# A change to a kernel

A Trainium2 kernel in raw Bass. Each change is traced through the code before it is run; then its result is given, and at the end why.

## The inputs

From the reference program:

~~~python
kernel_name = 'mk_dlrm_tower_d1_rec_r8_1f0086'
~~~

The reference program's inputs, by name, type and shape:

~~~text
r_bottom_output: float32 [2048, 128]
ids: int32 [2048, 26]
tbl_0: float32 [1000, 128]
tbl_1: float32 [1250, 128]
tbl_2: float32 [1250, 128]
tbl_3: float32 [1250, 128]
tbl_4: float32 [1250, 128]
tbl_5: float32 [1250, 128]
tbl_6: float32 [12500, 128]
tbl_7: float32 [1250, 128]
tbl_8: float32 [12500, 128]
tbl_9: float32 [12500, 128]
tbl_10: float32 [125000, 128]
tbl_11: float32 [12500, 128]
tbl_12: float32 [1250, 128]
tbl_13: float32 [1250, 128]
tbl_14: float32 [1250, 128]
tbl_15: float32 [12500, 128]
tbl_16: float32 [1250, 128]
tbl_17: float32 [12500, 128]
tbl_18: float32 [12500, 128]
tbl_19: float32 [1250, 128]
tbl_20: float32 [1000, 128]
tbl_21: float32 [1000, 128]
tbl_22: float32 [12500, 128]
tbl_23: float32 [1250, 128]
tbl_24: float32 [1250, 128]
tbl_25: float32 [1000, 128]
W_top1: float32 [479, 512]
b_top1: float32 [512]
W_top2: float32 [512, 256]
b_top2: float32 [256]
W_top3: float32 [256, 1]
~~~

## The kernel

This version passes the check below.

~~~python
import concourse.bass as bass
from concourse import mybir
from contextlib import ExitStack
BATCH = 2048
D = 128
N_TABLES = 26
N_FEAT = N_TABLES + 1
P = 128
TILES = BATCH // P
PAIR = 2
STEPS = TILES // PAIR
MB = PAIR * P
ROWS_PER_BLOCK = 125
ONE_HOT = {0: 1000, 20: 1000, 21: 1000, 25: 1000, 1: 1250, 2: 1250}
OH = list(ONE_HOT)
OH_BLOCKS = [ONE_HOT[f] // ROWS_PER_BLOCK for f in OH]
MAX_BLOCKS = max(OH_BLOCKS)
OH_AT = [sum(OH_BLOCKS[:m]) for m in range(len(OH))]
BLOCK_KINDS = sorted(set(OH_BLOCKS))
GATHERED = [f for f in range(N_TABLES) if f not in ONE_HOT]
SLOTS = [-1] + GATHERED + OH
N_ROWS = 1 + len(GATHERED)
GROUP = 4
GROUPS = -(-N_ROWS // GROUP)
FPAD = 28
QUAD = 32
HALF = N_FEAT // 2
ROWS_PER_K = 9
KT = N_FEAT // ROWS_PER_K
KP = ROWS_PER_K * HALF
TROW = N_FEAT + HALF
H1, H2 = 512, 256
NT1, NT2 = H1 // P, H2 // P
AHEAD = [("A", m) for m in range(5)]
READ_AFTER = {1: [5]}
RING_T0 = [e for j in range(GROUPS) for e in [("T", 0, j)] + [("A", m) for m in READ_AFTER.get(j, [])]]
EARLY_T1 = GROUPS - 1
RING = (RING_T0 + [("T", 1, j) for j in range(EARLY_T1)] + [("P", 0)]
        + [("T", 1, j) for j in range(EARLY_T1, GROUPS)] + AHEAD[:1] + [("P", 1)] + AHEAD[1:])
ENTRIES = len(RING)
BANKS = 3
PASSES = STEPS + 1
assert ENTRIES == PAIR * GROUPS + PAIR + len(OH)
def group_features(j):
    return range(j * GROUP, min((j + 1) * GROUP, N_ROWS))
def group_gathers(j):
    return [f for f in group_features(j) if f > 0]
def bank_of(entry):
    return RING.index(entry) % BANKS
def filled(step, entry, last=False):
    if last and entry == ("P", 1):
        return filled(step, entry) - 1
    if isinstance(step, int) and step == 0 and entry in AHEAD:
        return AHEAD.index(entry) + 1
    body = step - 1 if entry in AHEAD else step
    return len(AHEAD) + ENTRIES * body + RING.index(entry) + 1
def freed(body, entry):
    i = RING.index(entry)
    before = i - BANKS
    if before < 0:
        if isinstance(body, int) and body == 0:
            return max([n + 1 for n, e in enumerate(AHEAD) if bank_of(e) == i], default=0)
        before = max(k for k in range(ENTRIES) if k % BANKS == i) - ENTRIES
    return len(AHEAD) + ENTRIES * body + before + 1
def dlrm_tower(nc, bottom, ids, oh_ids, tables, oh_tables, row_ids, w1_pairs, w1_bottom, b1, w2, b2, w3, y):
    fp32, fp32r = mybir.dt.float32, mybir.dt.float32r
    ACT = mybir.ActivationFunctionType
    ALU = mybir.AluOpType
    ctx = ExitStack()
    with ctx:
        def sb(name, shape, dt=fp32):
            return ctx.enter_context(nc.sbuf_tensor(name, shape, dt))
        def ps(name, shape):
            return ctx.enter_context(nc.psum_tensor(name, shape, fp32))
        def sem(name):
            return ctx.enter_context(nc.semaphore(name))
        NG = len(GATHERED)
        ids_sb = sb("ids_sb", [P, PAIR, NG], mybir.dt.uint32)
        emb = sb("emb", [P, PAIR, N_ROWS, D])
        embT = sb("embT", [D, PAIR, P, FPAD])
        gramT = sb("gramT", [P, PAIR, N_FEAT + 1, TROW])
        pairs = sb("pairs", [P, PAIR, KT * KP])
        pairsT = sb("pairsT", [KP, KT, PAIR, P])
        w1z_sb = sb("w1z_sb", [KP, KT, H1])
        w1b_sb = sb("w1b_sb", [D, H1])
        w2_sb = sb("w2_sb", [P, NT1, H2])
        w3_sb = sb("w3_sb", [P, NT2])
        b1_sb = sb("b1_sb", [P, NT1])
        b2_sb = sb("b2_sb", [P, NT2])
        h1_sb = sb("h1_sb", [P, NT1, MB])
        h2_sb = sb("h2_sb", [P, NT2, MB])
        y_sb = sb("y_sb", [1, STEPS, MB])
        ident = sb("ident", [P, P])
        oh_ids_sb = gramT[0:len(OH), :, :, :].rearrange("f s g c -> f (s g c)")[:, 0:BATCH].bitcast(mybir.dt.int32)
        oh_ids_f = sb("oh_ids_f", [len(OH), STEPS, MB], fp32r)
        pick = sb("pick", [len(OH), len(OH), ROWS_PER_BLOCK], fp32r)
        row_ids_sb = sb("row_ids_sb", [ROWS_PER_BLOCK, len(BLOCK_KINDS), MAX_BLOCKS])
        staged = [sb(f"staged{i}", [ROWS_PER_BLOCK, MAX_BLOCKS, D]) for i in range(2)]
        table_hi = sb("table_hi", [ROWS_PER_BLOCK, sum(OH_BLOCKS), D], fp32r)
        table_lo = sb("table_lo", [ROWS_PER_BLOCK, sum(OH_BLOCKS), D], fp32r)
        onehot = [sb(f"onehot{i}", [ROWS_PER_BLOCK, MAX_BLOCKS, MB], fp32r) for i in range(2)]
        ring = [ps(f"ring{i}", [P, GROUP, P]) for i in range(BANKS)]
        gram_ps = ps("gram_ps", [P, QUAD, QUAD])
        id_ps = ps("id_ps", [P, 512])
        mlp_ps = [ps(f"mlp_ps{i}", [P, 512]) for i in range(2)]
        s_ids = [sem(f"ids_loaded_{s}") for s in range(PAIR)]
        s_bot = [sem(f"bottom_loaded_{s}") for s in range(PAIR)]
        s_const = sem("row_ids_loaded")
        s_tab = [sem(f"table_staged_{i}") for i in range(2)]
        s_w = sem("weights_loaded")
        s_id0 = sem("ident_zeroed")
        s_ident = sem("ident_ready")
        s_gz = sem("gram_psum_zeroed")
        s_emb = [[sem(f"gathered_{s}_{j}") for j in range(GROUPS)] for s in range(PAIR)]
        s_pick = sem("pick_and_ids_ready")
        s_hi = sem("table_hi_ready")
        s_lo = sem("table_lo_ready")
        s_bc = sem("ids_broadcast")
        s_oh = sem("onehot_ready")
        s_fill = sem("ring_filled")
        s_free = sem("ring_copied_out")
        s_gram = sem("gram_done")
        s_gT = sem("gram_transposed")
        s_wrap = sem("gram_wrapped")
        s_pack = sem("pairs_packed")
        s_m1 = sem("h1_products")
        s_h1 = sem("h1_ready")
        s_m2 = sem("h2_products")
        s_h2 = sem("h2_ready")
        s_m3 = sem("y_product")
        s_y = sem("y_ready")
        s_out = sem("y_stored")
        def nth(step, m):
            return len(OH) * step + m + 1
        block = ctx.enter_context(nc.Block())
        @block.sync
        def _(sp):
            def load_tile(step, slot):
                t = step * PAIR + slot
                sp.dma_start(ids_sb[:, slot, :], ids[:, bass.ds(t, 1), :].rearrange("p t f -> p (t f)")).then_inc(s_ids[slot], 16)
                sp.dma_start(emb[:, slot, 0, :], bottom[bass.ds(t * P, P), :]).then_inc(s_bot[slot], 16)
            load_tile(0, 0)
            sp.dma_start(oh_ids_sb, oh_ids).then_inc(s_const, 16)
            sp.dma_start(row_ids_sb[:, :, :], row_ids).then_inc(s_const, 16)
            for m, n in enumerate(OH_BLOCKS):
                if m >= 2:
                    sp.wait_ge(s_hi, m - 1)
                    sp.wait_ge(s_lo, m - 1)
                sp.dma_start(staged[m % 2][:, 0:n, :], oh_tables[m].rearrange("(p n) d -> p n d", n=n)).then_inc(s_tab[m % 2], 16)
                if m == 0:
                    load_tile(0, 1)
            sp.dma_start(w1z_sb[:, :, :], w1_pairs.rearrange("(k p) n -> p k n", p=KP)).then_inc(s_w, 16)
            sp.dma_start(w1b_sb[:, :], w1_bottom).then_inc(s_w, 16)
            sp.dma_start(w2_sb[:, :, :], w2.rearrange("(k p) n -> p k n", p=P)).then_inc(s_w, 16)
            sp.dma_start(w3_sb[:, :], w3).then_inc(s_w, 16)
            sp.dma_start(b1_sb[:, :], b1).then_inc(s_w, 16)
            sp.dma_start(b2_sb[:, :], b2).then_inc(s_w, 16)
            with sp.Fori(1, STEPS) as step:
                for slot in range(PAIR):
                    sp.wait_ge(s_fill, filled(step - 1, ("T", slot, GROUPS - 1)))
                    load_tile(step, slot)
            sp.wait_ge(s_y, PASSES)
            sp.dma_start(y.rearrange("b o -> o b"), y_sb[:, :, :].rearrange("o s m -> o (s m)")).then_inc(s_out, 16)
            sp.wait_ge(s_out, 16)
        @block.gpsimd
        def _(pool):
            pool.memset(ident[:, :], 0.0).then_inc(s_id0, 1)
            pool.wait_ge(s_id0, 1)
            pool.affine_select(out=ident[:, :], in_=ident[:, :], compare_op=ALU.not_equal, fill=1.0,
                               base=0, pattern=[[-1, P]], channel_multiplier=1).then_inc(s_ident, 1)
            def gather(step, slot, wait):
                pool.wait_ge(s_ids[slot], 16 * (step + 1))
                for j in range(GROUPS):
                    if wait:
                        pool.wait_ge(s_fill, filled(step - 1, ("T", slot, j)))
                        pool.nop(nofuse=True)
                    for f in group_gathers(j):
                        pool.indirect_dma_start(
                            out=emb[:, slot, f, :], out_offset=None, in_=tables[f - 1],
                            in_offset=bass.IndirectOffsetOnAxis(ap=ids_sb[:, slot, f - 1:f], axis=0),
                        ).then_inc(s_emb[slot][j], 16)
            for slot in range(PAIR):
                gather(0, slot, False)
            with pool.Fori(1, STEPS) as step:
                for slot in range(PAIR):
                    gather(step, slot, True)
        @block.tensor
        def _(pe):
            def wait_bank(body, entry):
                n = freed(body, entry)
                if not (isinstance(n, int) and n == 0):
                    pe.wait_ge(s_free, n)
            def broadcast_ids(step, m):
                if not (isinstance(step, int) and nth(step, m) == 1):
                    pe.wait_ge(s_oh, nth(step, m) - 1)
                    pe.nop(nofuse=True)
                pe.matmul(id_ps[0:ROWS_PER_BLOCK, 0:MB], pick[:, m, :],
                          oh_ids_f[:, bass.ds(step, 1), :].rearrange("f s m -> f (s m)"),
                          start=True, stop=True).then_inc(s_bc, 1)
            def read_table(step, body, m, first=False):
                entry = ("A", m)
                pe.wait_ge(s_oh, nth(step, m))
                if first:
                    pe.wait_ge(s_lo, m + 1)
                    pe.wait_ge(s_hi, m + 1)
                if body is not None:
                    wait_bank(body, entry)
                out = ring[bank_of(entry)][:, 0:PAIR, :].rearrange("p s b -> p (s b)")
                n = OH_BLOCKS[m]
                for b in range(n):
                    for part in (table_hi, table_lo):
                        last = pe.matmul(out, part[:, OH_AT[m] + b, :], onehot[m % 2][:, b, :],
                                         start=(b == 0 and part is table_hi), stop=(b == n - 1 and part is table_lo))
                last.then_inc(s_fill, 1)
            def transpose_group(step, slot, j, first):
                entry = ("T", slot, j)
                if j == 0:
                    pe.wait_ge(s_bot[slot], 16 * (step + 1))
                pe.wait_ge(s_emb[slot][j], 16 * len(group_gathers(j)) * (step + 1))
                wait_bank(step, entry)
                for i, f in enumerate(group_features(j)):
                    last = pe.transpose(ring[bank_of(entry)][:, i, :], emb[:, slot, f, :], ident[:, :])
                last.then_inc(s_fill, 1)
            def gram(step, slot, first):
                pe.wait_ge(s_free, filled(step, RING_T0[-1] if slot == 0 else ("T", 1, GROUPS - 1)))
                if first and slot == 0:
                    pe.wait_ge(s_gz, 1)
                else:
                    pe.wait_ge(s_gT, step * PAIR + slot)
                for q in range(QUAD):
                    for s in range(P // QUAD):
                        e = embT[:, slot, s * QUAD + q, 0:N_FEAT]
                        last = pe.matmul(gram_ps[s * QUAD:s * QUAD + N_FEAT, q, 0:N_FEAT], e, e,
                                         start=True, stop=True)
                last.then_inc(s_gram, 1)
            def transpose_pairs(step, slot):
                entry = ("P", slot)
                pe.wait_ge(s_pack, step * PAIR + slot + 1)
                wait_bank(step, entry)
                for k in range(KT):
                    last = pe.transpose(ring[bank_of(entry)][0:KP, k, :], pairs[:, slot, k * KP:(k + 1) * KP], ident[:, :])
                last.then_inc(s_fill, 1)
            def h1_products(p, n, tiles):
                if n >= 2:
                    pe.wait_ge(s_h1, p * NT1 + n - 1)
                out = mlp_ps[n % 2][:, 0:P * len(tiles)]
                at = slice(tiles[0], tiles[-1] + 1)
                for k in range(KT):
                    pe.matmul(out, w1z_sb[:, k, n * P:(n + 1) * P],
                              pairsT[:, k, at, :].rearrange("p s b -> p (s b)"), start=(k == 0), stop=False)
                pe.matmul(out, w1b_sb[:, n * P:(n + 1) * P], embT[:, at, :, 0],
                          start=False, stop=True).then_inc(s_m1, 1)
            def h2_products(p, n, tiles):
                pe.wait_ge(s_h1, (p + 1) * NT1)
                for k in range(NT1):
                    last = pe.matmul(mlp_ps[n][:, 0:P * len(tiles)], w2_sb[:, k, n * P:(n + 1) * P],
                                     h1_sb[:, k, 0:P * len(tiles)], start=(k == 0), stop=(k == NT1 - 1))
                last.then_inc(s_m2, 1)
            def y_product(p, tiles):
                pe.wait_ge(s_h2, (p + 1) * NT2)
                for k in range(NT2):
                    last = pe.matmul(mlp_ps[0][0:1, 0:P * len(tiles)], w3_sb[:, k:k + 1],
                                     h2_sb[:, k, 0:P * len(tiles)], start=(k == 0), stop=(k == NT2 - 1))
                last.then_inc(s_m3, 1)
            def mlp(p, tile):
                pe.wait_ge(s_y, p)
                for n in range(NT1):
                    h1_products(p, n, [tile])
                for n in range(NT2):
                    h2_products(p, n, [tile])
                y_product(p, [tile])
            def read_ahead(step, m):
                broadcast_ids(step + 1, m + 1)
                read_table(step + 1, step, m)
            both = [0, 1]
            def first_tile(step, first, last):
                for entry in RING_T0:
                    if entry[0] == "T":
                        transpose_group(step, 0, entry[2], first)
                    else:
                        if entry[1] + 1 < len(OH):
                            broadcast_ids(step, entry[1] + 1)
                        read_table(step, step, entry[1], first)
                if not last:
                    broadcast_ids(step + 1, 0)
                if not first:
                    h2_products(step - 1, 1, both)
                gram(step, 0, first)
            def step_of(step, first):
                first_tile(step, first, False)
                for j in range(EARLY_T1):
                    transpose_group(step, 1, j, first)
                transpose_pairs(step, 0)
                for j in range(EARLY_T1, GROUPS):
                    transpose_group(step, 1, j, first)
                if not first:
                    y_product(step - 1, both)
                gram(step, 1, first)
                read_ahead(step, 0)
                transpose_pairs(step, 1)
                read_ahead(step, 1)
                pe.wait_ge(s_free, filled(step, ("P", 1)))
                if first:
                    pe.wait_ge(s_w, 16 * 6)
                else:
                    pe.wait_ge(s_y, step)
                h1_products(step, 0, both)
                h1_products(step, 1, both)
                read_ahead(step, 2)
                h1_products(step, 2, both)
                h1_products(step, 3, both)
                read_ahead(step, 3)
                h2_products(step, 0, both)
                read_ahead(step, 4)
            def last_step(step):
                first_tile(step, False, True)
                for j in range(EARLY_T1):
                    transpose_group(step, 1, j, False)
                transpose_pairs(step, 0)
                y_product(step - 1, both)
                pe.wait_ge(s_free, filled(step, ("P", 0)))
                mlp(step, 0)
                for j in range(EARLY_T1, GROUPS):
                    transpose_group(step, 1, j, False)
                gram(step, 1, False)
                transpose_pairs(step, 1)
                pe.wait_ge(s_free, filled(step, ("P", 1), True))
                mlp(step + 1, 1)
            pe.wait_ge(s_pick, 2)
            pe.wait_ge(s_ident, 1)
            broadcast_ids(0, 0)
            for m in range(len(AHEAD)):
                broadcast_ids(0, m + 1)
                read_table(0, None, m, True)
            step_of(0, True)
            with pe.Fori(1, STEPS - 1) as step:
                step_of(step, False)
            last_step(STEPS - 1)
        @block.scalar
        def _(act):
            def copy_out(step, entry, last=False):
                act.wait_ge(s_fill, filled(step, entry, last))
                bank = ring[bank_of(entry)]
                if entry[0] == "A":
                    out, src = embT[:, :, :, N_ROWS + entry[1]], bank[:, 0:PAIR, :]
                elif entry[0] == "T":
                    n = len(group_features(entry[2]))
                    at = entry[2] * GROUP
                    out, src = embT[:, entry[1], :, at:at + n], bank[:, 0:n, :].rearrange("p f b -> p b f")
                else:
                    out, src = pairsT[:, :, entry[1], :], bank[0:KP, 0:KT, :]
                nc.scalar.copy(out, src).then_inc(s_free, 1)
            def pack_pairs(step, slot):
                t = step * PAIR + slot
                act.wait_ge(s_gT, t + 1)
                nc.scalar.copy(gramT[:, slot, HALF + 1:N_FEAT, N_FEAT:TROW],
                               gramT[:, slot, HALF + 1:N_FEAT, 0:HALF]).then_inc(s_wrap, 1)
                act.wait_ge(s_wrap, t + 1)
                skew = gramT[:, slot, :, :].rearrange("p g f -> p (g f)")[:, 1:1 + N_FEAT * (TROW + 1)]
                nc.scalar.copy(pairs[:, slot, :].rearrange("p (g c) -> p g c", c=HALF),
                               skew.rearrange("p (g c) -> p g c", c=TROW + 1)[:, :, 0:HALF]).then_inc(s_pack, 1)
            def h1_relu(p, n, tiles):
                act.wait_ge(s_m1, p * NT1 + n + 1)
                nc.scalar.activation(h1_sb[:, n, 0:P * len(tiles)], mlp_ps[n % 2][:, 0:P * len(tiles)], ACT.Relu,
                                     bias=b1_sb[:, n:n + 1]).then_inc(s_h1, 1)
            def h2_relu(p, n, tiles):
                act.wait_ge(s_m2, p * NT2 + n + 1)
                nc.scalar.activation(h2_sb[:, n, 0:P * len(tiles)], mlp_ps[n][:, 0:P * len(tiles)], ACT.Relu,
                                     bias=b2_sb[:, n:n + 1]).then_inc(s_h2, 1)
            def y_out(p, out):
                act.wait_ge(s_m3, p + 1)
                nc.scalar.copy(out, mlp_ps[0][0:1, 0:out.shape[1]]).then_inc(s_y, 1)
            def mlp(p, step, tile):
                for n in range(NT1):
                    h1_relu(p, n, [tile])
                for n in range(NT2):
                    h2_relu(p, n, [tile])
                y_out(p, y_sb[:, step, tile * P:(tile + 1) * P])
            both = [0, 1]
            def y_out_step(step):
                y_out(step, y_sb[:, bass.ds(step, 1), :].rearrange("o s m -> o (s m)"))
            def first_tile(step, first):
                for entry in RING_T0:
                    copy_out(step, entry)
                if not first:
                    h2_relu(step - 1, 1, both)
                pack_pairs(step, 0)
                for j in range(EARLY_T1):
                    copy_out(step, ("T", 1, j))
                copy_out(step, ("P", 0))
            def step_of(step, first):
                first_tile(step, first)
                for j in range(EARLY_T1, GROUPS):
                    copy_out(step, ("T", 1, j))
                if not first:
                    y_out_step(step - 1)
                pack_pairs(step, 1)
                copy_out(step + 1, ("A", 0))
                copy_out(step, ("P", 1))
                copy_out(step + 1, ("A", 1))
                h1_relu(step, 0, both)
                h1_relu(step, 1, both)
                copy_out(step + 1, ("A", 2))
                h1_relu(step, 2, both)
                h1_relu(step, 3, both)
                copy_out(step + 1, ("A", 3))
                h2_relu(step, 0, both)
                copy_out(step + 1, ("A", 4))
            def last_step(step):
                first_tile(step, False)
                y_out_step(step - 1)
                mlp(step, step, 0)
                for j in range(EARLY_T1, GROUPS):
                    copy_out(step, ("T", 1, j))
                pack_pairs(step, 1)
                copy_out(step, ("P", 1), True)
                mlp(step + 1, step, 1)
            for m, n in enumerate(OH_BLOCKS):
                act.wait_ge(s_tab[m % 2], 16 * (m // 2 + 1))
                nc.scalar.copy(table_hi[:, OH_AT[m]:OH_AT[m] + n, :], staged[m % 2][:, 0:n, :]).then_inc(s_hi, 1)
                if 1 <= m <= len(AHEAD):
                    copy_out(0, ("A", m - 1))
            act.wait_ge(s_w, 16 * 6)
            step_of(0, True)
            with act.Fori(1, STEPS - 1) as step:
                step_of(step, False)
            last_step(STEPS - 1)
        @block.vector
        def _(dve):
            def make_onehot(step, m, first=False):
                n = OH_BLOCKS[m]
                dve.wait_ge(s_bc, nth(step, m))
                if not (first and m < 2):
                    before = (step, m - 2) if m >= 2 else (step - 1, max(k for k in range(len(OH)) if k % 2 == m % 2))
                    dve.wait_ge(s_fill, filled(before[0], ("A", before[1])))
                rows = row_ids_sb[:, BLOCK_KINDS.index(n), 0:n]
                nc.vector.tensor_tensor(
                    out=onehot[m % 2][:, 0:n, :],
                    in0=id_ps[0:ROWS_PER_BLOCK, 0:MB].unsqueeze(1).to_broadcast([ROWS_PER_BLOCK, n, MB]),
                    in1=rows.unsqueeze(2).to_broadcast([ROWS_PER_BLOCK, n, MB]),
                    op=ALU.is_equal).then_inc(s_oh, 1)
            def transpose_gram(step, slot):
                t = step * PAIR + slot
                dve.wait_ge(s_gram, t + 1)
                nc.vector.transpose(gramT[:, slot, 0:N_FEAT, 0:QUAD],
                                    gram_ps[:, :, 0:N_FEAT].rearrange("p q g -> p g q")).then_inc(s_gT, 1)
            def step_of(step, first):
                for m in range(len(AHEAD) + 1, len(OH)):
                    make_onehot(step, m, first)
                make_onehot(step + 1, 0)
                transpose_gram(step, 0)
                transpose_gram(step, 1)
                for m in range(1, len(AHEAD) + 1):
                    make_onehot(step + 1, m)
            def last_step(step):
                for m in range(len(AHEAD) + 1, len(OH)):
                    make_onehot(step, m)
                transpose_gram(step, 0)
                transpose_gram(step, 1)
            def split_lo(m):
                n = OH_BLOCKS[m]
                dve.wait_ge(s_tab[m % 2], 16 * (m // 2 + 1))
                dve.wait_ge(s_hi, m + 1)
                nc.vector.tensor_tensor(out=table_lo[:, OH_AT[m]:OH_AT[m] + n, :], in0=staged[m % 2][:, 0:n, :],
                                        in1=table_hi[:, OH_AT[m]:OH_AT[m] + n, :].bitcast(fp32), op=ALU.subtract).then_inc(s_lo, 1)
            nc.vector.memset(gram_ps[:, :, :], 0.0).then_inc(s_gz, 1)
            dve.wait_ge(s_ident, 1)
            nc.vector.tensor_copy(pick[:, :, :], ident[0:len(OH), 0:len(OH)].unsqueeze(2).to_broadcast(
                [len(OH), len(OH), ROWS_PER_BLOCK])).then_inc(s_pick, 1)
            dve.wait_ge(s_const, 32)
            nc.vector.tensor_copy(oh_ids_f[:, :, :].rearrange("f s m -> f (s m)"), oh_ids_sb).then_inc(s_pick, 1)
            for m in range(len(OH)):
                if m <= len(AHEAD):
                    make_onehot(0, m, True)
                split_lo(m)
            step_of(0, True)
            with dve.Fori(1, STEPS - 1) as step:
                step_of(step, False)
            last_step(STEPS - 1)
def kernel(**inputs):
    import numpy as np
    import concourse.bacc as bacc
    from concourse import mybir as mb
    from concourse.bass_utils import run_bass_kernel_spmd as run
    nc = bacc.Bacc("TRN2", target_bir_lowering=False, num_devices=1)
    arrays = {}
    def dram_in(name, a):
        a = np.ascontiguousarray(a)
        arrays[name] = a
        return nc.dram_tensor(name, a.shape, mb.dt.from_np(a.dtype), kind="ExternalInput").ap()
    n_pairs = N_FEAT * HALF
    pair_row = {pair: i for i, pair in enumerate(zip(*(v.tolist() for v in np.triu_indices(N_FEAT, k=1))))}
    feature = [f + 1 for f in SLOTS]
    order = np.array([pair_row[tuple(sorted((feature[g], feature[(g + 1 + c) % N_FEAT])))]
                      for g in range(N_FEAT) for c in range(HALF)])
    row_ids = np.zeros((ROWS_PER_BLOCK, len(BLOCK_KINDS), MAX_BLOCKS), np.float32)
    for i, n in enumerate(BLOCK_KINDS):
        row_ids[:, i, :n] = np.arange(ROWS_PER_BLOCK * n).reshape(ROWS_PER_BLOCK, n)
    w1 = np.asarray(inputs["W_top1"])
    ids = np.asarray(inputs["ids"])
    args = [
        dram_in("bottom", inputs["r_bottom_output"]),
        dram_in("ids", ids[:, GATHERED].view(np.uint32).reshape(TILES, P, len(GATHERED)).transpose(1, 0, 2)),
        dram_in("oh_ids", ids[:, OH].T),
        [dram_in(f"tbl_{f}", inputs[f"tbl_{f}"]) for f in GATHERED],
        [dram_in(f"tbl_{f}", inputs[f"tbl_{f}"]) for f in OH],
        dram_in("row_ids", row_ids),
        dram_in("w1_pairs", w1[order]),
        dram_in("w1_bottom", w1[n_pairs:]),
        dram_in("b1", np.asarray(inputs["b_top1"]).reshape(NT1, P).T),
        dram_in("w2", inputs["W_top2"]),
        dram_in("b2", np.asarray(inputs["b_top2"]).reshape(NT2, P).T),
        dram_in("w3", np.asarray(inputs["W_top3"]).reshape(NT2, P).T),
    ]
    y = nc.dram_tensor("y", (BATCH, 1), mb.dt.float32, kind="ExternalOutput").ap()
    dlrm_tower(nc, *args, y)
    r = run(nc, [arrays], core_ids=[0])
    return r.results[0]["y"]
~~~

## The check

Each version is built for the chip and then run in the instruction-level simulator with its race detector on. The run must end, and the outputs must be finite and agree with the reference within bounds. A version can fail by a data race, a semaphore race, a deadlock, NaN or inf, wrong values, a read of memory that it has not written, or a refusal by the build. The simulator fills memory that was never written with NaN and refuses most reads of bytes that still belong to an earlier tile.

## Change 1, to the kernel above

~~~diff
--- before.py
+++ after.py
@@ -31,14 +31,17 @@
 TROW = N_FEAT + HALF
 H1, H2 = 512, 256
 NT1, NT2 = H1 // P, H2 // P
-AHEAD = [("A", m) for m in range(5)]
-READ_AFTER = {1: [5]}
+AHEAD = [("A", m) for m in range(4)]
+READ_AFTER = {1: [4], 3: [5]}
 RING_T0 = [e for j in range(GROUPS) for e in [("T", 0, j)] + [("A", m) for m in READ_AFTER.get(j, [])]]
-EARLY_T1 = GROUPS - 1
+EARLY_T1 = GROUPS - 2
 RING = (RING_T0 + [("T", 1, j) for j in range(EARLY_T1)] + [("P", 0)]
         + [("T", 1, j) for j in range(EARLY_T1, GROUPS)] + AHEAD[:1] + [("P", 1)] + AHEAD[1:])
 ENTRIES = len(RING)
 BANKS = 3
+BANK = [i % BANKS for i in range(ENTRIES)]
+if ENTRIES % BANKS == 1:
+    BANK[-1] = 1
 PASSES = STEPS + 1
 assert ENTRIES == PAIR * GROUPS + PAIR + len(OH)
 def group_features(j):
@@ -46,7 +49,7 @@
 def group_gathers(j):
     return [f for f in group_features(j) if f > 0]
 def bank_of(entry):
-    return RING.index(entry) % BANKS
+    return BANK[RING.index(entry)]
 def filled(step, entry, last=False):
     if last and entry == ("P", 1):
         return filled(step, entry) - 1
@@ -56,11 +59,13 @@
     return len(AHEAD) + ENTRIES * body + RING.index(entry) + 1
 def freed(body, entry):
     i = RING.index(entry)
-    before = i - BANKS
-    if before < 0:
-        if isinstance(body, int) and body == 0:
-            return max([n + 1 for n, e in enumerate(AHEAD) if bank_of(e) == i], default=0)
-        before = max(k for k in range(ENTRIES) if k % BANKS == i) - ENTRIES
+    same = [k for k in range(ENTRIES) if BANK[k] == BANK[i]]
+    if i > same[0]:
+        before = same[same.index(i) - 1]
+    elif isinstance(body, int) and body == 0:
+        return max([n + 1 for n, e in enumerate(AHEAD) if bank_of(e) == BANK[i]], default=0)
+    else:
+        before = same[-1] - ENTRIES
     return len(AHEAD) + ENTRIES * body + before + 1
 def dlrm_tower(nc, bottom, ids, oh_ids, tables, oh_tables, row_ids, w1_pairs, w1_bottom, b1, w2, b2, w3, y):
     fp32, fp32r = mybir.dt.float32, mybir.dt.float32r
@@ -240,32 +245,37 @@
                 for k in range(KT):
                     last = pe.transpose(ring[bank_of(entry)][0:KP, k, :], pairs[:, slot, k * KP:(k + 1) * KP], ident[:, :])
                 last.then_inc(s_fill, 1)
-            def h1_products(p, n, tiles):
+            def h1_products(p, n, tiles, pairs_in=None):
                 if n >= 2:
                     pe.wait_ge(s_h1, p * NT1 + n - 1)
                 out = mlp_ps[n % 2][:, 0:P * len(tiles)]
                 at = slice(tiles[0], tiles[-1] + 1)
+                pe.matmul(out, w1b_sb[:, n * P:(n + 1) * P], embT[:, at, :, 0], start=True, stop=False)
+                if n == 0:
+                    pe.wait_ge(s_free, pairs_in)
                 for k in range(KT):
-                    pe.matmul(out, w1z_sb[:, k, n * P:(n + 1) * P],
-                              pairsT[:, k, at, :].rearrange("p s b -> p (s b)"), start=(k == 0), stop=False)
-                pe.matmul(out, w1b_sb[:, n * P:(n + 1) * P], embT[:, at, :, 0],
-                          start=False, stop=True).then_inc(s_m1, 1)
+                    last = pe.matmul(out, w1z_sb[:, k, n * P:(n + 1) * P],
+                                     pairsT[:, k, at, :].rearrange("p s b -> p (s b)"), start=False, stop=(k == KT - 1))
+                last.then_inc(s_m1, 1)
             def h2_products(p, n, tiles):
-                pe.wait_ge(s_h1, (p + 1) * NT1)
                 for k in range(NT1):
+                    if n == 0 and k == 0:
+                        pe.wait_ge(s_h1, (p + 1) * NT1 - 1)
+                    if n == 0 and k == NT1 - 1:
+                        pe.wait_ge(s_h1, (p + 1) * NT1)
                     last = pe.matmul(mlp_ps[n][:, 0:P * len(tiles)], w2_sb[:, k, n * P:(n + 1) * P],
                                      h1_sb[:, k, 0:P * len(tiles)], start=(k == 0), stop=(k == NT1 - 1))
                 last.then_inc(s_m2, 1)
             def y_product(p, tiles):
-                pe.wait_ge(s_h2, (p + 1) * NT2)
                 for k in range(NT2):
+                    pe.wait_ge(s_h2, p * NT2 + k + 1)
                     last = pe.matmul(mlp_ps[0][0:1, 0:P * len(tiles)], w3_sb[:, k:k + 1],
                                      h2_sb[:, k, 0:P * len(tiles)], start=(k == 0), stop=(k == NT2 - 1))
                 last.then_inc(s_m3, 1)
-            def mlp(p, tile):
+            def mlp(p, tile, pairs_in):
                 pe.wait_ge(s_y, p)
                 for n in range(NT1):
-                    h1_products(p, n, [tile])
+                    h1_products(p, n, [tile], pairs_in)
                 for n in range(NT2):
                     h2_products(p, n, [tile])
                 y_product(p, [tile])
@@ -284,7 +294,7 @@
                 if not last:
                     broadcast_ids(step + 1, 0)
                 if not first:
-                    h2_products(step - 1, 1, both)
+                    h2_products(step - 1, 0, both)
                 gram(step, 0, first)
             def step_of(step, first):
                 first_tile(step, first, False)
@@ -294,38 +304,36 @@
                 for j in range(EARLY_T1, GROUPS):
                     transpose_group(step, 1, j, first)
                 if not first:
-                    y_product(step - 1, both)
+                    h2_products(step - 1, 1, both)
                 gram(step, 1, first)
                 read_ahead(step, 0)
                 transpose_pairs(step, 1)
+                if not first:
+                    y_product(step - 1, both)
                 read_ahead(step, 1)
-                pe.wait_ge(s_free, filled(step, ("P", 1)))
                 if first:
                     pe.wait_ge(s_w, 16 * 6)
                 else:
                     pe.wait_ge(s_y, step)
-                h1_products(step, 0, both)
+                h1_products(step, 0, both, filled(step, ("P", 1)))
                 h1_products(step, 1, both)
                 read_ahead(step, 2)
                 h1_products(step, 2, both)
                 h1_products(step, 3, both)
                 read_ahead(step, 3)
-                h2_products(step, 0, both)
-                read_ahead(step, 4)
             def last_step(step):
                 first_tile(step, False, True)
                 for j in range(EARLY_T1):
                     transpose_group(step, 1, j, False)
                 transpose_pairs(step, 0)
+                h2_products(step - 1, 1, both)
                 y_product(step - 1, both)
-                pe.wait_ge(s_free, filled(step, ("P", 0)))
-                mlp(step, 0)
+                mlp(step, 0, filled(step, ("P", 0)))
                 for j in range(EARLY_T1, GROUPS):
                     transpose_group(step, 1, j, False)
                 gram(step, 1, False)
                 transpose_pairs(step, 1)
-                pe.wait_ge(s_free, filled(step, ("P", 1), True))
-                mlp(step + 1, 1)
+                mlp(step + 1, 1, filled(step, ("P", 1), True))
             pe.wait_ge(s_pick, 2)
             pe.wait_ge(s_ident, 1)
             broadcast_ids(0, 0)
@@ -383,20 +391,23 @@
                 for entry in RING_T0:
                     copy_out(step, entry)
                 if not first:
-                    h2_relu(step - 1, 1, both)
-                pack_pairs(step, 0)
+                    h2_relu(step - 1, 0, both)
                 for j in range(EARLY_T1):
                     copy_out(step, ("T", 1, j))
+                    if j == 1:
+                        pack_pairs(step, 0)
                 copy_out(step, ("P", 0))
             def step_of(step, first):
                 first_tile(step, first)
                 for j in range(EARLY_T1, GROUPS):
                     copy_out(step, ("T", 1, j))
                 if not first:
-                    y_out_step(step - 1)
+                    h2_relu(step - 1, 1, both)
                 pack_pairs(step, 1)
                 copy_out(step + 1, ("A", 0))
                 copy_out(step, ("P", 1))
+                if not first:
+                    y_out_step(step - 1)
                 copy_out(step + 1, ("A", 1))
                 h1_relu(step, 0, both)
                 h1_relu(step, 1, both)
@@ -404,10 +415,9 @@
                 h1_relu(step, 2, both)
                 h1_relu(step, 3, both)
                 copy_out(step + 1, ("A", 3))
-                h2_relu(step, 0, both)
-                copy_out(step + 1, ("A", 4))
             def last_step(step):
                 first_tile(step, False)
+                h2_relu(step - 1, 1, both)
                 y_out_step(step - 1)
                 mlp(step, step, 0)
                 for j in range(EARLY_T1, GROUPS):
~~~

### Trace

1. The diff, in order.
   - Constants: AHEAD falls from 5 to 4, READ_AFTER becomes {1:[4], 3:[5]}, EARLY_T1 becomes 4. These move ring entries, banks and some `filled`/`freed` numbers.
   - BANK list, `bank_of` and `freed` are rewritten (ring banks, s_free).
   - `h1_products` issues the w1b matmul first and waits s_free inside the group (mlp_ps, embT, pairsT, s_m1).
   - `h2_products` splits its s_h1 wait, and only for n == 0.
   - `y_product` waits s_h2 per k.
   - `mlp` passes `pairs_in`.
   - PE: h2 product 0 moves to the next `first_tile`, h2 product 1 to after T(1,5), y_product to after P1. `read_ahead(step, 4)` goes.
   - ACT: relus, y_out and pack_pairs(step, 0) move to match, and the A4 copy goes.

2. Ring layout. GROUPS = 6, so ENTRIES = 12+2+6 = 20. Indices: T00 0, T01 1, A4 2, T02 3, T03 4, A5 5, T04 6, T05 7, T10..T13 8..11, P0 12, T14 13, T15 14, A0 15, P1 16, A1 17, A2 18, A3 19. 20 % 3 = 2, so `BANK[-1] = 1` does not fire, though 19 % 3 is 1 anyway. Bank 0 holds 0,3,6,9,12,15,18; bank 1 holds 1,4,...,16,19; bank 2 holds 2,5,...,14,17.

3. Does `freed` name the right predecessor? Body 0: T00 has A0 and A2 in bank 0, giving 3; T01 has A3, giving 4; A4 has A1, giving 2. Body 1: T00 takes 18-20 = -2, so 4+20-2+1 = 23, which equals filled for A2 of body 0 (4+18+1). T01 gets 24 and A4 gets 22, matching A3 and A1. Within a body P1 (16) waits on 13. All match.

4. Preamble, where `body` is None and no bank wait exists. A0 takes bank 0, A1 bank 2, A2 bank 0 again, A3 bank 1. Is A2 ordered after the copy of A0? A2 waits `s_hi` >= 3. ACT runs hi0, hi1, copy A0, hi2, copy A1. The Trainium skill gives ScalarE a strict FIFO queue, which gives issue order. Completion order needs more: hi2 increments at its own completion, behind the copy of A0 on one in-order engine pipe. The earlier layout also put A0 and A2 in one bank (indices 14 and 17) under the same waits, so the dependency is unchanged in kind. ACT copies A0..A3 at m = 1..4 and PE fills exactly four. Counts agree.

5. One-hot traffic. DVE preamble makes m = 0..4, and PE preamble broadcasts 0..4. In a step PE broadcasts m = 5 at A4, reads A4, later reads A5, broadcasts (step+1, 0), then 1..4 in read_ahead 0..3. DVE: `range(5, 6)` makes m = 5, which was an empty range before; then (step+1, 0), both grams, then 1..4. Orders agree.
   - m = 5 rewrites onehot[1], waiting filled(step, A3): 4 at step 0, and 4+20*step afterwards. A3 is its last reader.
   - (step+1, 0) rewrites onehot[0] after filled(step, A4) = 7 at step 0. Correct.
   - (step+1, 1) waits A5, 10 at step 0. Correct.
   - id_ps is protected by s_oh >= nth-1 on each broadcast.
   - In step 0, A4 waits s_lo/s_hi >= 5 and A5 waits >= 6. DVE reaches split_lo(5) needing only A2's fill, so there is no cycle. SP's m = 5 load needs counts of 4.

6. Fill order against copy order. PE step: T0 entries, h2(step-1, 0), gram 0, T10..T13, P0, T14, T15, h2(step-1, 1), gram 1, A0, P1, y, A1, h1 0/1, A2, h1 2/3, A3. ACT: T0 copies, h2_relu 0, T10, T11, pack 0, T12, T13, P0, T14, T15, h2_relu 1, pack 1, A0, P1, y_out, A1, and so on. Can PE stall before P0? T12 needs the copy of index 7, and T13 needs index 8 (T10); both precede pack 0. P0 needs index 9 (T11) and s_pack. Pack 0 needs s_gT, from a gram issued before T10. No cycle. At y: ACT finished h2_relu 1 before P1, and y_out follows P1 on both sides.

7. h1_products. The w1b matmul reads embT column 0 of both slots before the pairs wait. Who wrote them? The copies of T00 and T10, and gram(step, 1) already waited `s_free` for T15, index 14. w1b_sb and w1z_sb are behind `s_w` 96 at step 0. mlp_ps[0] is free by `s_y` >= step. pairsT is then protected by filled(step, P1), which includes P0. The group has start only on w1b and stop on k = 2; no other matmul enters that bank, so the written-bits stay valid. n = 1..3 follow in order and need no new wait for pairsT.

8. embT overwrite. The next step's T00 copy follows h1_relu(step, 3) on ACT, which waited for every h1 product. Copies A0..A3 of step+1 follow pack(step, 1), which waited for gram 1. Both orders survive the moves.

9. h2_products(p, 0). At k = 0, s_h1 >= 4p+3 means relu 2 has read mlp_ps[0] and h1_sb 0..2 are ready; k = 3 waits 4p+4. ACT may be reading mlp_ps[1] meanwhile, a different bank. h2_products(p, 1) has no wait: the earlier 4p+4 covers h1_sb and the last read of mlp_ps[1]. It always follows product 0 on PE, including in last_step.

10. y_product. k = 0 needs s_h2 >= 2p+1: h2_relu 0 has emptied mlp_ps[0] and written h2_sb 0. k = 1 needs 2p+2. h1_relu(step, 0) overwrites h1_sb only after ACT has waited m2 for both h2 products. h2_sb is rewritten after y_out waited s_m3.

11. Last step, 7. First_tile does A4, A5, h2(6, 0), gram 0. Then T10..T13, P0, h2(6, 1), y(6), giving s_y = 7. `mlp(7, 0, ...)` waits s_y 7, then s_free through P0. T14, T15, gram 1 and P1 follow. A0 is absent, so P1's count is 4+140+17-1 = 160, exactly what `last=True` yields. The second `mlp` waits s_y 8, and SP waits PASSES = 9. ACT does the same sequence.

12. gramT and pairs. pack(step, 0) now sits two copies later. The next gram 0 waits s_free of T05 in step+1, after that pack, so DVE cannot rewrite gramT early. pairs slot 0 is repacked after the P0 copy waited for its transposes. Pool and SP waits use `filled` by name and follow the new indices.

13. Legality: no shapes, dtypes or allocations change, and symbolic waits stay affine in `step`.

14. Weighing. No fault was found. The riskiest access is h2_products(p, 0) entering mlp_ps[0] before the last relu; it is closed by `pe.wait_ge(s_h1, (p + 1) * NT1 - 1)` together with the k == NT1 - 1 wait. The forecast is a pass.

Verdict before the run: it passes the check (chance of passing: 92 in 100).

### Result

The version passed the check.

## Why change 1 passed

A near version failed with a data race:

~~~text
PsumBankConflict: PSUM bank conflict (core 0): Activation READ(mlp_ps0) and the earlier PE WRITE(mlp_ps0) both use PSUM bank 6, partitions 0-31, and nothing orders them: the earlier instruction is PE instruction #3376 and engine Activation is only synchronized with PE instructions through #3370.
Prior Instruction I-1932 :  PE Matmult wait:S[h1_ready]>=30 out=[dt.float32@mlp_ps0_set:[[512, 128], [1, 128]]] in=[dt.float32@h1_sb_set+256:[[1024, 128], [1, 128]], dt.float32@w2_sb_set+256:[[1024, 128], [1, 128]]] start_tensor_calc=False stop_tensor_calc=False tile_size=(128, 128) tile_position=(0, 0) 
[cut]
~~~

From that version to this one:

~~~diff
--- before.py
+++ after.py
@@ -260,6 +260,8 @@
             def h2_products(p, n, tiles):
                 for k in range(NT1):
-                    if n == 0:
-                        pe.wait_ge(s_h1, p * NT1 + k + 1)
+                    if n == 0 and k == 0:
+                        pe.wait_ge(s_h1, (p + 1) * NT1 - 1)
+                    if n == 0 and k == NT1 - 1:
+                        pe.wait_ge(s_h1, (p + 1) * NT1)
                     last = pe.matmul(mlp_ps[n][:, 0:P * len(tiles)], w2_sb[:, k, n * P:(n + 1) * P],
                                      h1_sb[:, k, 0:P * len(tiles)], start=(k == 0), stop=(k == NT1 - 1))
~~~

The weakest place is `h2_products(p, 0)` entering `mlp_ps[0]`. `h1_relu(p, 2)` reads that same buffer, since `out = mlp_ps[n % 2]`. Its increment brings `s_h1` to 4p+3, so `pe.wait_ge(s_h1, (p + 1) * NT1 - 1)` before k = 0 puts the first write after that read. The k = NT1 - 1 wait then covers `h1_sb[3]` and the last read of `mlp_ps[1]`.

The near version waited for `p * NT1 + k + 1`. The printed matmul waits `S[h1_ready]>=30`, reads `h1_sb` at +256 and has start False: p = 7, k = 1, a 128-column pass, hence `mlp(7, 0, ...)`. A count of 30 covers relus 0 and 1 only. The Activation read is not printed; it is likely relu 2.

In the full steps, the T01 transpose of the next step waits for the A3 copy, which ACT issues after relu 3, so ring waits stand in front of product 0. Inside `mlp` no ring entry lies between, which fits the report at p = 7. The kernel before the change waited `(p + 1) * NT1` ahead of the whole group.

The rule, from the PSUM page and the message: two engines need an order on one bank and quadrant. A group's first write also needs the old contents read, which follows from the code.

The trace in hindsight. The forecast was right. Step 9 decided it: "relu 2 has read mlp_ps[0]" at 4p+3 is the condition the near version lacked.

Step 5 is false in one place: "DVE reaches split_lo(5) needing only A2's fill". `split_lo(5)` also waits `s_hi` >= 6, and ACT issues that table copy after `copy_out(0, ("A", 3))`, so A3's fill is needed too. A3 needs `s_hi` and `s_lo` at 4 and `s_oh` at 4, all reachable earlier, so no cycle arises. The other ring numbers recount correctly, 7, 10, 23 and 160 among them.

The pass settles, for the simulator, the step 4 doubt about A0 and A2 sharing a bank without a bank wait; it says nothing about the chip.

To carry over. When one wait ahead of a matmul group is split per k, check the first write as well as each operand: it must still follow the last read of the output bank, in every caller, including tail passes without the steady loop's other waits.
